# A change to a kernel

A Trainium2 kernel in raw Bass. Each change is traced through the code before it is run; then its result is given, and at the end why.

## The inputs

The reference program's inputs, by name, type and shape:

~~~text
x: float32 [32, 128, 128]
ctx_1024: float32 [32, 77, 128]
L0_xattn_Wq: float32 [128, 128]
L0_xattn_bq: float32 [128]
L0_xattn_Wk: float32 [128, 128]
L0_xattn_bk: float32 [128]
L0_xattn_Wv: float32 [128, 128]
L0_xattn_bv: float32 [128]
L0_xattn_Wo: float32 [128, 128]
L0_xattn_bo: float32 [128]
L0_ffn_Wg: float32 [8, 128]
L0_ffn_W1: float32 [8, 256, 128]
L0_ffn_b1: float32 [8, 256]
L0_ffn_W2: float32 [8, 256, 128]
L0_ffn_b2: float32 [8, 256]
L0_ffn_W3: float32 [8, 128, 256]
L0_ffn_b3: float32 [8, 128]
L1_xattn_Wq: float32 [128, 128]
L1_xattn_bq: float32 [128]
L1_xattn_Wk: float32 [128, 128]
L1_xattn_bk: float32 [128]
L1_xattn_Wv: float32 [128, 128]
L1_xattn_bv: float32 [128]
L1_xattn_Wp: float32 [128, 128]
L1_xattn_bp: float32 [128]
L1_ffn_rW: float32 [128, 8]
L1_ffn_rb: float32 [8]
L1_ffn_W1: float32 [8, 128, 512]
L1_ffn_b1: float32 [8, 512]
L1_ffn_W2: float32 [8, 512, 128]
L1_ffn_b2: float32 [8, 128]
L1_ffn_sW1: float32 [2, 128, 512]
L1_ffn_sb1: float32 [2, 512]
L1_ffn_sW2: float32 [2, 512, 128]
L1_ffn_sb2: float32 [2, 128]
~~~

## The kernel

This version passes the check below. Parts that the changes do not touch are left out, as marked.

~~~python
import numpy as np
import concourse.bass as bass
from concourse import mybir
from contextlib import ExitStack
F32 = mybir.dt.float32
F32R = mybir.dt.float32r
BF16 = mybir.dt.bfloat16
F16 = mybir.dt.float16
I32 = mybir.dt.int32
ALU = mybir.AluOpType
ACT = mybir.ActivationFunctionType
AX = mybir.AxisListType
P = 128
NT = 32
NK = 77
H = 16
DH = P // H
HG = 4
NG = H // HG
# ... lines 20 to 22 left out
NPAIR = NT * TOPK
# ... lines 24 to 42 left out
NTOK = NT * P
# ... lines 44 to 47 left out
NGRP = NT // GT
CT = GT
NCH = NT // CT
NPS = CT * TOPK
HALF = H // 2
SPAN = HALF * NK
NCK = -(-SPAN // P)
# ... lines 55 to 68 left out
K_REV = K_H4 + HG
# ... lines 70 to 80 left out
def constants():
# ... lines 82 to 90 left out
    c[:, K_H4:K_REV] = i[:, None] // DH % HG == np.arange(HG)
# ... lines 92 to 128 left out
def value_pieces():
    out = []
    for h in range(HALF):
        for c in range(NCK):
            f0, f1 = max(h * NK, c * P), min((h + 1) * NK, (c + 1) * P)
            if f0 < f1:
                b = 3 * (h // HG) + c - 2 * (h // HG)
                out.append((h, f0 - h * NK, f1 - h * NK, f0 - c * P, b * 32 + h % HG * DH))
# ... lines 137 to 143 left out
def spread_constants():
    c = np.zeros((P, D_N), np.float32)
    k, f = np.arange(P), np.arange(P)
    for t in range(GT):
        for b in range(6):
            for r in range(P):
                h = (P * chunk_of(b) + r) // NK
                if h // HG == b // 3:
                    at = (t * 6 + b) * 32 + t * HG + h % HG
                    c[r, [at, at + 16]] = 1.0
        src = 32 * (f // 32) + HG * t + f % 32 // DH
        c[:, D_X + t * P:D_X + (t + 1) * P] = k[:, None] == src[None, :]
    return c
def after(eng, sem, count):
    if isinstance(count, int) and count <= 0:
        return
    eng.wait_ge(sem, count)
# ... lines 161 to 177 left out
W_R1 = W_P1 + P
W_N = W_R1 + E
def build(nc, a, out):
    ctx = ExitStack()
    with ctx:
        sems = {}
        def S(name):
            if name not in sems:
                sems[name] = ctx.enter_context(nc.semaphore(name))
            return sems[name]
        def sb(name, shape, dt=F32):
            return ctx.enter_context(nc.sbuf_tensor(name, shape, dt))
        x_sb = sb("x_sb", [P, NT, P])
        xa = sb("xa", [P, NT, TOPK, ROW])
        ids = sb("ids", [P, NPAIR], I32)
        w_all = sb("w_all", [P, NWB * WMAX])
        w_blk = [w_all[:, i * WMAX:(i + 1) * WMAX] for i in range(NWB)]
        w_sh = sb("w_sh", [P, WSC])
        sb2 = sb("sb2", [P, 1])
        cst = sb("cst", [P, K_N])
        wa = sb("wa", [P, W_N])
        wq0, wk0, wv0, wo0 = (wa[:, i:i + P] for i in (W_Q0, W_K0, W_V0, W_O0))
        wq1, wk1, wv1, wp1 = (wa[:, i:i + P] for i in (W_Q1, W_K1, W_V1, W_P1))
        wr = [wa[:, i:i + E] for i in (W_R0, W_R1)]
        qk_col = wa[:, 0:4]
        bias = sb("bias", [P, 6, P])
        rb = sb("rb", [P, E])
        tri = sb("tri", [P, P], BF16)
        pairm = sb("pairm", [P, P], BF16)
        same = sb("same", [P, P], BF16)
        ones_b = sb("ones_b", [P, 1], BF16)
        ones_row = sb("ones_row", [1, P])
        ones_3 = sb("ones_3", [3, NK], BF16)
        parts = sb("parts", [3, 3, P], BF16)
        rest = sb("rest", [3, P])
        bias_3 = sb("bias_3", [3, P], BF16)
        ident = cst[:, K_ID:K_TRI]
        warm = sb("warm", [P, P])
        kvm_all = sb("kvm_all", [P, NT * KVC])
        wide = [sb(f"wide{g}", [P, 512]) for g in range(NG)]
        smax = sb("smax", [P, H])
        sm = sb("sm", [P, SPAN + NCK * P])
        kf4 = sb("kf4", [P, GT * NK])
        rden = sb("rden", [P, P])
        nd = sb("nd", [P, 3, GT * P])
        cxm = sb("cxm", [P, 3, GT * H])
        lent = [sb(f"lent{i}", [P, 1024])[:] for i in range(2)]
        lg = sb("lg", [P, NT, E])
        lg2 = sb("lg2", [P, CT, E])
        eqs = sb("eqs", [P, CT, E])
        top = sb("top", [P, TOPK, CT])
        first = sb("first", [P, TOPK, CT])
        high_ = [sb(f"high{i}", [P, CT], I32) for i in range(2)]
        oh = sb("oh", [P, NT, TOPK, E], BF16)
        delta = [sb(f"delta{i}", [P, CT]) for i in range(2)]
        exd = [sb(f"exd{i}", [P, CT]) for i in range(2)]
        wsum = sb("wsum", [P, CT])
        gate = [xa[:, :, c, P + 1:P + 2].rearrange("p t o -> p (t o)") for c in range(TOPK)]
        csum = sb("csum", [P, NCH, P], BF16)
        down_m = sb("down_m", [P, P], BF16)
        vals = sb("vals", [P, 3], BF16)
        left = sb("left", [P, NGRP])
        big = sb("big", [P, 1])
        odd = sb("odd", [P, 1])
        needs = sb("needs", [P, NGRP + 1], BF16)
        class_ = sb("class_", [P, NGRP], BF16)
        order_ = sb("order_", [P, 2 * NGRP])
        place = sb("place", [P, 1])
        halved = sb("halved", [P, 1])
        halves_ = sb("halves_", [P, 1], BF16)
        small_ = sb("small_", [P, 1])
        place1 = sb("place1", [P, 1])
        place2 = sb("place2", [P, 1])
        at1 = sb("at1", [P, NB], BF16)
        at2 = sb("at2", [P, NB], BF16)
        read_by = sb("read_by", [P, 1], BF16)
        late = sb("late", [P, 1], BF16)
        row_at = sb("row_at", [1, NB])
        upto = sb("upto", [1, NB])
        low = sb("low", [1, NYB])
        low_i = sb("low_i", [1, NYB], I32)
        e_i = sb("e_i", [1, 3, NB], I32)
        tail_i = sb("tail_i", [1, E], I32)
# ... lines 261 to 270 left out
        xeT_all = sb("xeT_all", [P, NT * P])
# ... lines 272 to 274 left out
        ctx_all = xeT_all[:, 0:NT * NK]
        dcst = xeT_all[:, NT * NK:NT * NK + D_N]
        pT = [[w[:] for w in ws] for ws in (wide, hS)]
        kblk = [[b[i][:].rearrange("p c n -> p (c n)")[:, k * HG * NK:(k + 1) * HG * NK]
# ... lines 279 to 293 left out
        quads = [ctx.enter_context(nc.psum_tensor(f"quad{i}", [P, 2048], F32)) for i in range(2)]
        pairs = [q[:, i * 1024:(i + 1) * 1024] for q in quads for i in range(2)]
        bank = [p[:, i * 512:(i + 1) * 512] for p in pairs for i in range(2)]
        nums_ = [p[:].rearrange("p (t c) -> p t c", t=GT) for p in pairs]
# ... lines 298 to 305 left out
        def value_stage(u):
            at = V_STAGE + u % 2 * GT * P
            return w_all[0:NK, at:at + GT * P]
        def kvm(g):
            return kvm_all[:, g * GT * KVC:(g + 1) * GT * KVC].rearrange("p (t c) -> p t c", t=GT)
        def unit_columns(n):
            return (3, NCK - 3)[n % 2] * P
# ... lines 313 to 343 left out
        def _(sp):
# ... lines 345 to 348 left out
            def contexts(t0, t1, name):
                sp.dma_start(ctx_all[:, t0 * NK:t1 * NK].rearrange("d (t k) -> d t k", k=NK),
# ... lines 351 to 365 left out
            contexts(NEARLY * GT, NT, f"ctx_in{NEARLY}")
            inputs(NEARLY * GT, NT, f"x_in{NEARLY}")
# ... lines 368 to 379 left out
            def routed(l):
# ... lines 381 to 388 left out
                def block_rows(u, r=None):
# ... lines 390 to 393 left out
                    if u == u0 + NFRONT:
                        sp.wait_ge(S(f"rows{l}"), TOPK * 16 * (NT - GT))
# ... lines 396 to 425 left out
                    if u + AHEAD < u1:
                        block_rows(u + AHEAD)
                    for g in range(G_READ):
                        if u - u0 == slots_for(g) + 1:
                            for k in range(NYB):
                                sp.wait_ge(S(f"y_out{k}"), landed(u0 + slots_for(g), k))
                            results(l, g)
                    for g in range(G_STORED if l else 0):
                        if u - u0 == slots_for(g) + 6:
                            sp.wait_ge(S("combined"), NGRP + g + 1)
                            stored_group(sp, g)
                    i = u - u1 + NYB
                    if l and i >= 0:
                        if i == 0:
                            sp.wait_ge(S("low_set"), 1)
                        counts.append(sp.value_load(low_i[0:1, i:i + 1], min_val=16, max_val=2 * 16 * 2 * NQ))
                if l:
                    for k in range(NYB):
                        sp.wait_ge(S(f"y_out{k}"), counts[k])
                    results(l, G_READ)
                for k in range(NYB):
                    sp.wait_ge(S(f"y_out{k}"), landed(u1, k))
                for g in range(G_READ + l, NGRP):
                    results(l, g)
            def results(l, g):
                for c, name in ((0, "low_in"), (1, "high_in")):
                    r = c * NTOK + g * GT * P
                    sp.dma_start(xa[:, GT * g:GT * (g + 1), c, 0:P],
                                 y_dram[l][r:r + GT * P, :].rearrange("(t p) d -> p t d", p=P))\
                        .then_inc(S(f"{name}{g}"), 16)
            routed(0)
            routed(1)
            sp.wait_ge(S("stored"), 16 * NGRP)
        @block.gpsimd
        def _(pool):
            g = nc.gpsimd
            g.memset(half4[:], -0.5).then_inc(S("pool_const"), 1)
            g.memset(ebase[:], float(np.exp(1.0))).then_inc(S("pool_const"), 1)
            g.memset(ones_row[:], 1.0).then_inc(S("pool_const"), 1)
            g.memset(mark[:], 0.0).then_inc(S("sorted"), 1)
            g.memset(w_all[:, 0:2 * GT * VB], 0.0).then_inc(S("pool_const"), 1)
            g.memset(sm[:, 2 * SPAN:SPAN + NCK * P], 0.0).then_inc(S("pool_const"), 1)
            for i in range(2):
                g.memset(kvm_all[:].rearrange("p (t c) -> p t c", t=NT)[:, i::2, P:P + 1], 1.0).then_inc(S("pool_const"), 1)
            pool.wait_ge(S("pool_const"), 7)
            links = [0]
            def link(ins):
                links[0] += 1
                ins.then_inc(S("pool_link"), 1)
                pool.wait_ge(S("pool_link"), links[0])
            def inverse_std(l, w, name, u):
                pool.wait_ge(S(f"{name}_var"), NGRP * l + u + 1)
                if name == "ln" and l == 0:
                    after(pool, S("xn_ready0"), u)
                link(g.tensor_scalar(ve4[w][:], mv4[w][:, :, 1], EPS, None, ALU.add))
                link(g.tensor_tensor(rstd4[w][:], ve4[w][:], half4[:], ALU.pow))
                link(g.tensor_tensor(nmr4[w][:], mv4[w][:, :, 0], rstd4[w][:], ALU.mult))
                g.tensor_scalar(nmr4[w][:], nmr4[w][:], -1.0, None, ALU.mult).then_inc(S(f"{name}_norm"), 1)
            def gate_exp(l, c):
                k = NCH * l + c
                pool.wait_ge(S("delta"), k + 1)
                if k == 0:
                    pool.wait_ge(S("ids_in"), 16)
                hi, ts = high_[c % 2], slice(c * CT, (c + 1) * CT)
                to = ids[:].rearrange("p (t c) -> p t c", c=TOPK)
                for i, op in ((0, ALU.add), (1, ALU.subtract)):
                    g.tensor_tensor(xa[:, ts, i, P].bitcast(I32), to[:, ts, i], hi[:], op).then_inc(S("ids_set"), 1)
                g.tensor_tensor(exd[c % 2][:], ebase[:], delta[c % 2][:], ALU.pow).then_inc(S("gexp"), 1)
            def scatter(l, c, a_, b):
                pool.wait_ge(S("slots"), NCH * l + c + 1)
                pool.wait_ge(S("ids_set"), TOPK * (NCH * l + c + 1))
                if l == 1:
                    pool.wait_ge(S("xe_ready1"), 2 * (c + 1))
                for j in range(a_, b):
                    i = NPS * c + j
                    g.indirect_dma_start(xs_dram[l], bass.IndirectOffsetOnAxis(ap=slot_i[:, i:i + 1], axis=0),
                                         xa[:, GT * c + j // TOPK, j % TOPK, :], None)\
                        .then_inc(S("rows_last" if c == U_LAST else f"rows{l}"), 16)
            def attention0():
                def residual_bias(u):
                    pool.wait_ge(S("xn_ready0"), u + 1)
                    pool.wait_ge(S("bias0_ready"), 1)
                    xg = x_sb[:, GT * u:GT * (u + 1), :]
                    g.tensor_tensor(xg, xg, bias[:, 0, :].unsqueeze(1).to_broadcast([P, GT, P]), ALU.add)\
                        .then_inc(S("x_bias0"), 1)
                def keys(u):
                    pool.wait_ge(S("kf_ready"), u + 1)
                    after(pool, S("s_done"), GT * (u - 1))
                    for t in range(GT):
                        last = g.tensor_tensor(kblk[u % 2][t].rearrange("p (h k) -> p h k", h=HG),
                                               kf4[:, t * NK:(t + 1) * NK].unsqueeze(1).to_broadcast([P, HG, NK]),
                                               cst[:, K_H4:K_REV].unsqueeze(2).to_broadcast([P, HG, NK]), ALU.mult)
                    last.then_inc(S("kblk_ready"), 1)
                for v in range(-1, NGRP):
# ... lines 520 to 531 left out
                    if v == -1:
                        g.tensor_copy(kvm_all[:].rearrange("p (t c) -> p t c", t=NT)[:, :, P + H:KVC],
                                      cst[:, K_H16:K_H4].unsqueeze(1).to_broadcast([P, NT, H])).then_inc(S("kvm_const"), 1)
# ... lines 535 to 577 left out
            def rows_sorted(l):
                pool.wait_ge(S("xs_padded"), 16 * (l + 1) * E)
                pool.wait_ge(S(f"rows{l}"), TOPK * 16 * (NT - GT))
# ... lines 581 to 589 left out
        def _(act):
# ... lines 591 to 598 left out
            act.wait_ge(S("pool_const"), 7)
# ... lines 600 to 605 left out
            def keep_input(u):
                act.wait_ge(S("lne_norm"), u + 1)
                for t in range(GT):
                    last = normed(1, t, xa[:, GT * u + t, :, 0:P],
                                  x_sb[:, GT * u + t, :].unsqueeze(1).to_broadcast([P, TOPK, P]))
# ... lines 611 to 618 left out
            def context_values(g):
                act.wait_ge(S("cx_vals"), g + 1)
                copy_out(kvm(g)[0:NK, :, 0:P], bank[2 + g % 2][0:NK, :].rearrange("k (t d) -> k t d", t=GT))\
                    .then_inc(S("cx_v"), 1)
            def context_exp(g):
                act.wait_ge(S("cx_sub"), g + 1)
                s_.activation(cxk[g][0:NK, :], cxk[g][0:NK, :], ACT.Exp).then_inc(S("cx_exp"), 1)
            def attention0():
                def exps(T, gs):
                    for gr in gs:
                        G = NG * T + gr
                        act.wait_ge(S("t_done"), G + 1)
                        after(act, S("pvn_done"), T - 1)
                        n = unit_columns(gr)
                        s_.activation(pT[T % 2][gr][:, 0:n], bank[4 + gr % 2][:, 0:n], ACT.Exp, scale=SCALE)\
# ... lines 634 to 646 left out
                def key_features(u):
                    act.wait_ge(S("k_done"), u + 1)
                    after(act, S("kblk_ready"), u)
                    s_.activation(kf4[:], bank[7][:, 0:GT * NK], ACT.Identity, bias=qk_col[:, 1:2])\
                        .then_inc(S("kf_ready"), 1)
                def values_kept(u):
# ... lines 653 to 656 left out
                    copy_out(value_stage(u), bank[7 if u else 5][0:NK, :]).then_inc(S("v_kept"), 1)
# ... lines 658 to 669 left out
                for T in range(-GT, NT):
# ... lines 671 to 820 left out
        def _(dve):
            v = nc.vector
            links = [0]
            def link(ins):
                links[0] += 1
                ins.then_inc(S("route"), 1)
                dve.wait_ge(S("route"), links[0])
            def choose(l, c, k):
                ts = slice(c * CT, (c + 1) * CT)
                def over_e(ap):
                    return ap.unsqueeze(2).to_broadcast([P, CT, E])
                rev = cst[:, K_REV:K_BASE].unsqueeze(1).to_broadcast([P, CT, E])
# ... lines 833 to 838 left out
                link(v.reduce_max(top[:, k, :], src, AX.X))
                link(v.tensor_tensor(eqs[:], src, over_e(top[:, k, :]), ALU.is_equal))
                link(v.tensor_tensor(eqs[:], eqs[:], rev, ALU.mult))
                link(v.reduce_max(first[:, k, :], eqs[:], AX.X))
                link(v.tensor_tensor(oh[:, ts, k, :], rev, over_e(first[:, k, :]), ALU.is_equal))
                if k == 1:
                    after(dve, S("gexp"), NCH * l + c - 1)
                    link(v.tensor_tensor(delta[c % 2][:], top[:, 1, :], top[:, 0, :], ALU.subtract))
                    link(v.tensor_tensor(top[:, 0, :], first[:, 0, :], first[:, 1, :], ALU.is_lt))
                    v.tensor_scalar(high_[c % 2][:], top[:, 0, :], float(NTOK), None, ALU.mult).then_inc(S("delta"), 1)
            def sums(l, c):
                n = NPS * E
                dve.wait_ge(S("colsum"), NCH * l + c + 1)
                v.tensor_copy(csum[0:n, c, :], rank_bank(l)[0:n, 0:1].to_broadcast([n, P])).then_inc(S("csum"), 1)
# ... lines 853 to 861 left out
            def slots(l, c):
# ... lines 863 to 866 left out
                link(v.tensor_tensor(posn[:, 0:n, :], rank_bank(l)[:, 0:n * E].rearrange("p (c e) -> p c e", e=E),
                                     cst[:, K_BASE:K_DOWN].unsqueeze(1).to_broadcast([P, n, E]), ALU.add))
                link(v.tensor_tensor(posn[:, 0:n, :], posn[:, 0:n, :], oh[:, ts, :, :].rearrange("p t c e -> p (t c) e"),
                                     ALU.mult))
                link(v.reduce_sum(slot[:, 0:n], posn[:, 0:n, :], AX.X))
# ... lines 872 to 876 left out
            def list_classes(l):
                dve.wait_ge(S("counts"), l + 1)
                link(v.tensor_tensor(left[:], list_bank(l)[:, E:E + NGRP], cst[:, K_LEV:K_LEV + 1].to_broadcast([P, NGRP]),
                                     ALU.subtract))
                link(v.tensor_single_scalar(big[:], left[:, NGRP - 1:NGRP], float(P), ALU.is_gt))
                link(v.scalar_tensor_tensor(needs[:, 1:NGRP + 1], left[:], 0.0, big[:].to_broadcast([P, NGRP]),
                                            ALU.is_gt, ALU.mult))
                v.scalar_tensor_tensor(odd[:], left[:, NGRP - 1:NGRP], 0.0, big[:], ALU.is_gt, ALU.subtract)
                v.tensor_tensor(class_[:], needs[:, 1:NGRP + 1], needs[:, 0:NGRP], ALU.subtract)
                v.tensor_single_scalar(late[:], left[:, NGRP - 2:NGRP - 1], float(BLK), ALU.is_lt)
                v.tensor_single_scalar(read_by[:], left[:, G_READ:G_READ + 1], 0.0, ALU.is_gt).then_inc(S("list_made"), 1)
            def list_halves(l):
# ... lines 889 to 893 left out
                link(v.reduce_sum(place[:], order_[:], AX.X))
# ... lines 895 to 898 left out
                link(v.tensor_tensor(at1[:], cst[:, K_BIGS:K_SMALLS], place[:].to_broadcast([P, NB]), ALU.is_equal))
            def list_slots(l):
# ... lines 901 to 904 left out
                v.tensor_tensor(at2[:], cst[:, K_SMALLS:K_SPARE], place2[:].to_broadcast([P, NB]), ALU.is_equal)
# ... lines 906 to 917 left out
            def low_counts():
                need = list_bank(1)[0:1, 64 + 3 * NB:64 + 4 * NB]
                link(v.tensor_tensor(upto[:], need, cst[0:1, K_AFTER:K_N], ALU.mult))
                link(v.reduce_max(low[:], upto[:].rearrange("p (j k) -> p k j", k=NYB), AX.X))
                v.tensor_scalar(low_i[:], low[:], 16.0, None, ALU.max).then_inc(S("low_set"), 1)
            def routed(l):
# ... lines 924 to 939 left out
                def outputs(u):
# ... lines 941 to 944 left out
                    v.tensor_tensor(y, down_bank(u)[:, 0:n * P].rearrange("p (t d) -> p t d", t=n),
                                    w_blk[u % NWB][:, ycol:ycol + P].unsqueeze(1).to_broadcast([P, n, P]), ALU.add)\
                        .then_inc(S("y_sum"), 1)
                    if l == 1:
                        dve.wait_ge(S("y_sum"), u + 1)
                        v.tensor_tensor(y, y, xr[u % NXR][:, 0:n, P + 1:P + 2].to_broadcast([P, n, P]), ALU.mult)\
# ... lines 951 to 1005 left out
                xg = x_sb[:, GT * g:GT * (g + 1), :]
                v.tensor_tensor(xg, xg, xa[:, GT * g:GT * (g + 1), c, 0:P], ALU.add).then_inc(S(done), 1)
            def moments(l, w, name, u):
                for t in range(GT):
                    last = v.bn_stats(bns[w][:, t, :], x_sb[:, GT * u + t, :])
                link(last)
                if name == "ln" and l == 0:
                    after(dve, S("ln_norm"), u)
                for t in range(GT):
                    last = v.bn_aggr(mv4[w][:, t, :], bns[w][:, t, :])
                last.then_inc(S(f"{name}_var"), 1)
            def heads(ap):
                return ap.rearrange("p (h d) -> p h d", d=DH)
            def context_shift(g):
                k = heads(bank[g % 2][0:NK, :])
                dve.wait_ge(S("cx_keys"), g + 1)
                after(dve, S("cx_sub"), g)
                link(v.reduce_max(cxm[0:NK, 0, :], k, AX.X))
                v.tensor_tensor(heads(cxk[g][0:NK, :]), k, cxm[0:NK, 0, :].unsqueeze(2).to_broadcast([NK, GT * H, DH]),
                                ALU.subtract).then_inc(S("cx_sub"), 1)
            def context_soft(g, step):
                cx = heads(cxk[g][0:NK, :])
                if step == 0:
                    dve.wait_ge(S("cx_exp"), g + 1)
                    after(dve, S("cx_soft"), g)
                    link(v.reduce_sum(cxm[0:NK, 1, :], cx, AX.X))
                if step == 1:
                    link(v.reciprocal(cxm[0:NK, 2, :], cxm[0:NK, 1, :]))
                if step == 2:
                    v.tensor_tensor(cx, cx, cxm[0:NK, 2, :].unsqueeze(2).to_broadcast([NK, GT * H, DH]), ALU.mult)\
                        .then_inc(S("cx_soft"), 1)
            def context_kept(g):
                got = pairs[3][:].rearrange("p (b c) -> p b c", b=2)[:, :, 0:2 * (P + 1)]\
                    .rearrange("p b (t c) -> p b t c", t=2)
                kv = kvm(g).rearrange("p (b t) c -> p b t c", b=2)
                dve.wait_ge(S("kvp_done"), g + 1)
                v.tensor_tensor(kv[:, :, :, 0:P], got[:, :, :, 0:P],
                                cst[:, K_BD:K_H16].unsqueeze(1).unsqueeze(1).to_broadcast([P, 2, 2, P]), ALU.mult)
                v.tensor_tensor(kv[:, :, :, P:P + H],
# ... lines 1045 to 1060 stand in the diff
                    dve.wait_ge(S("nd_kept"), GT * u + t + 1)
                    before = nd[:, 1, 0:P] if t == 1 else rden[:]
                    link(v.tensor_tensor(rden[:], before, nd[:, 1, t * P:(t + 1) * P], ALU.add))
                def inverse_sums(u):
                    add_sums(u, 3)
                    v.reciprocal(rden[:], rden[:]).then_inc(S("rden"), 1)
                def logits(u):
                    dve.wait_ge(S("logit_done0"), u + 1)
                    v.tensor_copy(lg[:, GT * u:GT * (u + 1), :], bank[logit_bank(u)][:, 0:GT * E].rearrange("p (t e) -> p t e", e=E))\
                        .then_inc(S("lg_ready"), 1)
                    dve.wait_ge(S("lg_ready"), u + 1)
                def output(u):
                    dve.wait_ge(S("rdx_done"), u + 1)
                    v.tensor_tensor(oT0, nd[:, u % 2 * 2, :], bank[rdx_bank(u)][:], ALU.mult).then_inc(S("o_ready0"), 1)
                def residual(u):
                    dve.wait_ge(S("proj_done0"), u + 1)
                    dve.wait_ge(S("x_bias0"), u + 1)
                    v.tensor_tensor(tiles(u), tiles(u), bank[proj_bank(u)][:].rearrange("p (t d) -> p t d", t=GT), ALU.add)\
                        .then_inc(S("x_added0"), 1)
                    dve.wait_ge(S("x_added0"), u + 1)
                def first_window(v_, s):
                    if s == 0 and live(v_ - 3):
                        gates(0, v_ - 3)
                    if s == 2 and live(v_ - 1):
                        output(v_ - 1)
                    if s == 3 and live(v_ - 1):
                        residual(v_ - 1)
                def second_window(v_, s):
                    if s == 0 and live(v_ - 3):
                        slots(0, v_ - 3)
                    if s == 0 and live(v_ - 1):
                        inverse_sums(v_ - 1)
                    if s == 3 and live(v_ - 1):
                        moments(0, 1, "lne", v_ - 1)
                    if s == (3 if v_ < 0 else 1) and live(v_ + 2):
                        dve.wait_ge(S(f"x_in{min(v_ + 2, NEARLY)}"), 16)
                        moments(0, 0, "ln", v_ + 2)
                    if s == 1 and live(v_ - 2):
                        logits(v_ - 2)
                    if s == 2 and live(v_ - 2):
                        choose(0, v_ - 2, 0)
                        choose(0, v_ - 2, 1)
                    if s == 3 and live(v_ - 2):
                        sums(0, v_ - 2)
                    if s > 1 and live(v_):
                        add_sums(v_, s - 1)
                def key_bias():
                    b = bias[0:3, 3, :]
                    v.memset(ones_3[:], 1.0)
                    link(v.tensor_copy(parts[:, 0, :], b))
                    link(v.tensor_tensor(rest[:], b, parts[:, 0, :], ALU.subtract))
                    link(v.tensor_copy(parts[:, 1, :], rest[:]))
                    link(v.tensor_tensor(rest[:], rest[:], parts[:, 1, :], ALU.subtract))
                    link(v.tensor_copy(parts[:, 2, :], rest[:]))
                    for k in range(3):
                        link(v.tensor_tensor(parts[:, k, :], parts[:, k, :], cst[0:3, K_ID + k:K_ID + k + 1].to_broadcast([3, P]),
                                             ALU.mult))
                    link(v.tensor_tensor(bias_3[:], parts[:, 0, :], parts[:, 1, :], ALU.add))
                    v.tensor_tensor(bias_3[:], bias_3[:], parts[:, 2, :], ALU.add).then_inc(S("bias0_ready"), 1)
                link(v.memset(warm[:], 0.0))
                dve.wait_ge(S("x_in0"), 16)
                moments(0, 0, "ln", 0)
                dve.wait_ge(S("cst_in"), 16)
                v.memset(ones_b[:], 1.0).then_inc(S("dve_const"), 1)
                link(v.memset(needs[:, 0:1], 0.0))
                v.tensor_copy(tri[:], cst[:, K_TRI:K_PAIR]).then_inc(S("dve_const"), 1)
                v.tensor_copy(pairm[:], cst[:, K_PAIR:K_SAME]).then_inc(S("dve_const"), 1)
                v.tensor_copy(same[:], cst[:, K_SAME:K_BD]).then_inc(S("dve_const"), 1)
                v.tensor_copy(down_m[:], cst[:, K_DOWN:K_LEV]).then_inc(S("dve_const"), 1)
                v.tensor_copy(vals[:], cst[:, K_VAL:K_BIGS]).then_inc(S("dve_const"), 1)
                dve.wait_ge(S("head_in"), 16)
                v.tensor_copy(rden[:], qk_col[:, 2:3].to_broadcast([P, P])).then_inc(S("bv_wide"), 1)
                dve.wait_ge(S("kvm_const"), 1)
# ... lines 1134 to 1143 stand in the diff
                        dve.wait_ge(S("bias_in0"), 32)
                        v.tensor_tensor(bias[:, 0, :], bank[6][:, 0:P], bias[:, 1, :], ALU.add)\
                            .then_inc(S("bias0_ready"), 1)
                    if T == 2:
                        key_bias()
                inverse_sums(U_LAST)
                gates(0, U_LAST - 2)
                slots(0, U_LAST - 2)
                output(U_LAST)
                v.tensor_copy(rden[:], qk_col[:, 3:4].to_broadcast([P, P])).then_inc(S("bv_wide"), 1)
                residual(U_LAST)
                moments(0, 1, "lne", U_LAST)
                logits(U_LAST - 1)
                choose(0, U_LAST - 1, 0)
                choose(0, U_LAST - 1, 1)
                sums(0, U_LAST - 1)
                context_shift(0)
                gates(0, U_LAST - 1)
                slots(0, U_LAST - 1)
                context_shift(1)
                logits(U_LAST)
                choose(0, U_LAST, 0)
                choose(0, U_LAST, 1)
                sums(0, U_LAST)
                context_shift(2)
                region_tails(0)
                list_classes(0)
                gates(0, U_LAST)
                slots(0, U_LAST)
                list_halves(0)
                context_shift(3)
                list_slots(0)
                list_rows(0)
                context_shift(4)
                dve.wait_ge(S("bv_done"), 2)
                dve.wait_ge(S("bias_in1"), 16 * 3)
                v.tensor_tensor(bias[:, 5, :], bank[5][:, 0:P], bias[:, 5, :], ALU.add).then_inc(S("bias1_ready"), 1)
                for g in range(5, NGRP):
# ... lines 1182 to 1187 left out
            def over_d(ap):
                return ap.unsqueeze(2).to_broadcast([P, GT * H, DH])
# ... lines 1190 to 1203 left out
            def with_bias(u):
                dve.wait_ge(S("xn_ready1"), u + 1)
                v.tensor_tensor(tiles(u), tiles(u), bias[:, 5, :].unsqueeze(1).to_broadcast([P, GT, P]), ALU.add)\
                    .then_inc(S("x_bias1"), 1)
            def query(u):
                dve.wait_ge(S("q1_done"), u + 1)
                link(v.tensor_tensor(qb4.rearrange("p (t d) -> p t d", t=GT),
                                     line_bank("query", u)[:].rearrange("p (t d) -> p t d", t=GT),
                                     bias[:, 2, :].unsqueeze(1).to_broadcast([P, GT, P]), ALU.add))
                link(v.reduce_max(fmax4[:], heads(qb4), AX.X))
                v.tensor_tensor(heads(qb4), heads(qb4), over_d(fmax4[:]), ALU.subtract).then_inc(S("f_sub"), 1)
# ... lines 1215 to 1221 left out
            def logits(u):
                dve.wait_ge(S("logit_done1"), u + 1)
                v.tensor_tensor(lg[:, GT * u:GT * (u + 1), :],
                                line_bank("logits", u)[:, 0:GT * E].rearrange("p (t e) -> p t e", e=E),
                                rb[:].unsqueeze(1).to_broadcast([P, GT, E]), ALU.add).then_inc(S("lg_ready"), 1)
                dve.wait_ge(S("lg_ready"), NGRP + u + 1)
            def output(u, steps=(0, 1)):
                def by_tile(ap):
                    return ap.rearrange("p (t h d) -> p t h d", t=GT, d=DH)
                def over(a, b):
                    return frec4[:, :, a:b].unsqueeze(3).to_broadcast([P, GT, H, DH])
# ... lines 1233 to 1294 left out
        def _(pe):
# ... lines 1296 to 1298 left out
            def turn(out_, in_):
                return nc.tensor.transpose(out_, in_, ident)
# ... lines 1301 to 1333 left out
                for k, (by1, by2) in enumerate(((vals[:, 0:1], vals[:, 0:1]), (vals[:, 1:2], vals[:, 2:3]),
                                                (ones_b[:], ones_b[:]), (read_by[:], read_by[:]),
                                                (late[:], late[:]))):
                    o_ = list_bank(l)[0:1, 64 + k * NB:64 + (k + 1) * NB]
                    mm(o_, by1, at1[:], start=True, stop=False)
                    last = mm(o_, by2, at2[:], start=False, stop=True)
                last.then_inc(S("list_summed"), 1)
            def context_values(g):
                after(pe, S("cx_v"), g - 1)
                for t in range(GT):
                    at = (GT * g + t) * NK
                    last = one(bank[2 + g % 2][0:NK, t * P:(t + 1) * P], ctx_all[:, at:at + NK], wv1)
                last.then_inc(S("cx_vals"), 1)
            def context_keys(g):
                after(pe, S("cx_sub"), g - 1)
                if g == 0:
                    pe.wait_ge(S("bias0_ready"), 2)
                mm(bank[g % 2][0:NK, :], ones_3[:], bias_3[:].unsqueeze(1).to_broadcast([3, GT, P]), start=True, stop=False)
                for t in range(GT):
                    at = (GT * g + t) * NK
                    last = mm(bank[g % 2][0:NK, t * P:(t + 1) * P], ctx_all[:, at:at + NK], wk1,
                              start=False, stop=(t == GT - 1))
                last.then_inc(S("cx_keys"), 1)
            def context_product(g):
                pe.wait_ge(S("cx_soft"), g + 1)
                after(pe, S("kvm_ready"), g)
                for t in range(GT):
                    at = t // 2 * 512 + t % 2 * (P + 1)
                    last = one(pairs[3][:, at:at + P + 1], cxk[g][0:NK, t * P:(t + 1) * P],
                               kvm(g)[0:NK, t, 0:P + 1])
                last.then_inc(S("kvp_done"), 1)
            def attention0():
                def tile(ap, t):
                    return ap[:, t * P:(t + 1) * P]
                def busy(n, reps, b=3):
                    for _ in range(n):
                        one(bank[b][:, 0:reps * P], warm[:], warm[:].unsqueeze(1).to_broadcast([P, reps, P]))
                def score(T):
                    u, t = divmod(T, GT)
# ... lines 1373 to 1379 stand in the diff
                    last.then_inc(S("s_done"), 1)
# ... lines 1381 to 1387 stand in the diff
                        for i in range(unit_columns(gr) // P):
                            last = turn(tile(bank[4 + gr % 2], i), tile(sm[:, gr // 2 * SPAN:], 3 * (gr % 2) + i))
                        last.then_inc(S("t_done"), 1)
                def weights_of(T, gr, i):
                    c = chunk_of(3 * (gr % 2) + i)
                    return tile(pT[T % 2][gr // 2 * 2 + c // 3], c % 3)
                def weighted(T):
                    u, t = divmod(T, GT)
                    pe.wait_ge(S("exp_done"), NG * (T + 1))
                    if t == 0:
                        pe.wait_ge(S("vm_ready"), vm_count(u + 1))
                        if u == 0:
                            pe.wait_ge(S("vm_ready_a"), 16 * NVA)
                    for i in range(3):
                        for gr in range(NG):
                            r = slice(32 * gr, 32 * gr + 32)
                            at = (gr * 3 + i) * 32
                            last = mm(weighted_at[r, u % 2, :], vm(u, t)[:, at:at + 32], weights_of(T, gr, i),
                                      start=(i == 0), stop=(i == 2))
                    last.then_inc(S("pvn_done"), 1)
                def summed(T):
                    u, t = divmod(T, GT)
                    if T == 0:
                        pe.wait_ge(S("dcst_in"), 16)
                    pe.wait_ge(S("exp_done"), NG * (T + 1))
                    for i in range(3):
                        for gr in range(NG):
                            r = slice(32 * gr, 32 * gr + 32)
                            at = (t * 6 + gr % 2 * 3 + i) * 32
                            mm(weighted_at[r, 1 - u % 2, :], dcst[:, at:at + 32], weights_of(T, gr, i), start=(i == 0), stop=(i == 2))
                def logits(u):
                    pe.wait_ge(S("xeT_ready0"), u + 1)
                    for t in range(GT):
                        last = one(bank[logit_bank(u)][:, t * E:(t + 1) * E], tile(xeT0, t), wr[0])
                    last.then_inc(S("logit_done0"), 1)
                def expand(u):
                    pe.wait_ge(S("rden"), u + 1)
                    if u != U_LAST:
                        after(pe, S("lg_ready"), u)
                    for t in range(GT):
                        last = one(tile(bank[rdx_bank(u)], t), dcst[:, D_X + t * P:D_X + (t + 1) * P], rden[:])
                    last.then_inc(S("rdx_done"), 1)
                def kept_turned(u):
# ... lines 1431 to 1433 left out
                    for t in range(GT):
                        last = turn(tile(bank[kept_bank(u)], t), xa[:, GT * u + t, 0, 0:P])
                    last.then_inc(S("xeT_done0"), 1)
                def keys(u):
                    after(pe, S("qT_ready"), u)
                    if u == 0:
                        pe.wait_ge(S("head_in"), 16)
                    pe.wait_ge(S(f"ctx_in{min(u, NEARLY)}"), 16)
                    one(bank[7][:, 0:GT * NK], wk0, ctx_all[:, u * GT * NK:(u + 1) * GT * NK])\
                        .then_inc(S("k_done"), 1)
                def values(u):
                    pe.wait_ge(S("kf_ready"), u + 1)
                    if u == 0:
                        pe.wait_ge(S("wa_in"), 16)
                    for t in range(GT):
                        at = (GT * u + t) * NK
                        last = one(tile(bank[7 if u else 5], t)[0:NK, :], ctx_all[:, at:at + NK], wv0)
                    last.then_inc(S("v_done"), 1)
                def input_turned(u):
                    if u == 0:
                        pe.wait_ge(S("cst_in"), 16)
                    else:
                        pe.wait_ge(S("v_kept"), u + 1)
                    for t in range(GT):
                        if u == 0 and t < GT - 1:
                            pe.wait_ge(S("xn_tile"), t + 1)
                        else:
                            pe.wait_ge(S("xn_ready0"), u + 1)
                        last = turn(tile(bank[7], t), tile(xn0, t))
                    last.then_inc(S("xnT_done0"), 1)
                def query(u):
                    pe.wait_ge(S("xnT_ready0"), u + 1)
                    one(bank[7][:], wq0, xnT0).then_inc(S("q_done0"), 1)
                def project(u):
                    pe.wait_ge(S("o_ready0"), u + 1)
                    for t in range(GT):
                        last = one(tile(bank[proj_bank(u)], t), tile(oT0, t), wo0)
                    last.then_inc(S("proj_done0"), 1)
                pe.wait_ge(S("route"), 1)
                busy(3, 4)
                for T in range(-GT, NT):
# ... lines 1475 to 1482 stand in the diff
                        busy(1, 4, 6)
                    if s == 1 and live(v - 2):
                        logits(v - 2)
                    if s == 2 and live(v + 1):
                        input_turned(v + 1)
# ... lines 1488 to 1493 stand in the diff
                        busy(1, 4, 6)
                    if s == 0 and live(v + 1):
                        keys(v + 1)
                    if s == 1 and live(v + 1):
                        values(v + 1)
                    if s == 2 and live(v - 1):
                        project(v - 1)
                    if T == -2:
                        busy(1, 2)
                    if s == 2 and live(v + 1):
                        query(v + 1)
                    if T == -2:
                        busy(1, 2)
                    if s == 3 and live(v - 2):
                        ranks(0, v - 2)
                    if live(v):
                        summed(T)
                        weighted(T)
                    if s == 0 and live(v - 2):
                        kept_turned(v - 2)
                    if s == 1 and live(v - 1):
                        expand(v - 1)
                    if T == -3:
                        pe.wait_ge(S("bv_wide"), 1)
                        one(bank[6][:, 0:P], rden[:], wo0).then_inc(S("bv_done"), 1)
# ... lines 1519 to 1525 stand in the diff
                project(U_LAST)
                logits(U_LAST - 1)
                context_keys(1)
                context_values(0)
                context_values(1)
                column_sums(0, U_LAST - 1)
                ranks(0, U_LAST - 1)
                kept_turned(U_LAST)
                context_values(2)
                logits(U_LAST)
                context_keys(2)
                context_values(3)
                pe.wait_ge(S("slots"), U_LAST)
                column_sums(0, U_LAST)
                ranks(0, U_LAST)
                pe.wait_ge(S("bv_wide"), 2)
                one(bank[5][:, 0:P], rden[:], wp1).then_inc(S("bv_done"), 1)
                list_order(0)
                context_keys(3)
                list_smalls(0)
                context_values(4)
                list_found(0)
                for g in range(4, NGRP):
                    context_keys(g)
                    if live(g + 1):
                        context_values(g + 1)
            def routed(l):
                nc_ = (NC0, NC1)[l]
                nu = UP // P
                u0, u1 = l * NB, (l + 1) * NB
                def h_count(u):
                    return NC0 * NB * l + nc_ * (u - u0)
                def turn_x(u):
                    pe.wait_ge(S(f"xr_in{u % NXR}"), 16 * (u // NXR + 1))
                    after(pe, S("xT_ready"), u)
                    if l == 0:
                        after(pe, S("y_sum"), u - 3)
                    for t in range(tiles_of(u)):
                        last = turn(rows_bank(u)[:, t * P:(t + 1) * P], xr[u % NXR][:, t, 0:P])
# ... lines 1565 to 1616 left out
            def tile(ap, t):
                return ap[:, t * P:(t + 1) * P]
# ... lines 1619 to 1640 left out
            def shared_turn(u):
# ... lines 1642 to 1644 left out
                for t in range(GT):
                    last = turn(tile(bank[7], t), tile(yS[u % 2], t))
                last.then_inc(S("sT_done"), 1)
            def turns(to, src, name):
                for t in range(GT):
                    last = turn(tile(to, t), src(t))
# ... lines 1651 to 1755 left out
def kernel(**inputs):
# ... lines 1757 to 1777 left out
    pp, tt, cc = np.ogrid[:P, :NT, :TOPK]
# ... lines 1779 to 1790 left out
    out = nc.dram_tensor("out", (NT, P, P), F32, kind="ExternalOutput").ap()
# ... lines 1792 to 1794 left out
~~~

## The check

Each version is built for the chip and then run in the instruction-level simulator with its race detector on. The run must end, and the outputs must be finite and agree with the reference within bounds. A version can fail by a data race, a semaphore race, a deadlock, NaN or inf, wrong values, a read of memory that it has not written, or a refusal by the build. The simulator fills memory that was never written with NaN and refuses most reads of bytes that still belong to an earlier tile.

## Change 1, to the kernel above

~~~diff
--- before.py
+++ after.py
@@ -1045,16 +1045,20 @@
                                 cst[:, K_H16:K_H4].unsqueeze(1).unsqueeze(1).to_broadcast([P, 2, 2, H]),
                                 got[:, :, :, P:P + 1].to_broadcast([P, 2, 2, H]), ALU.mult).then_inc(S("kvm_ready"), 1)
             def attention0():
-                scores = quads[0][:].rearrange("q (b c) -> q b c", b=NG)[:, :, 0:HG * NK]\
-                    .rearrange("q b (h k) -> q b h k", h=HG)
-                maxima = smax[:].rearrange("q (b h) -> q b h", b=NG)
-                def score_max(T):
+                def scores(ab):
+                    return pairs[ab].rearrange("q (b c) -> q b c", b=2)[:, :, 0:HG * NK]\
+                        .rearrange("q b (h k) -> q b h k", h=HG)
+                def maxima(ab):
+                    return smax[:, ab * HALF:(ab + 1) * HALF].rearrange("q (b h) -> q b h", b=2)
+                def score_max(T, ab):
                     dve.wait_ge(S("s_done"), T + 1)
-                    link(v.reduce_max(maxima, scores, AX.X))
-                def score_sub(T):
-                    after(dve, S("t_done"), NG * T)
-                    v.tensor_tensor(sm[:, 0:2 * SPAN].rearrange("q (b h k) -> q b h k", b=NG, k=NK), scores,
-                                    maxima.unsqueeze(3).to_broadcast([P, NG, HG, NK]), ALU.subtract).then_inc(S("s_sub"), 1)
+                    link(v.reduce_max(maxima(ab), scores(ab), AX.X))
+                def score_sub(T, ab):
+                    after(dve, S("t_done"), NG * (T - 1) + 2 * ab + 2)
+                    if ab == 1 and T > 0:
+                        dve.wait_ge(S("t_done"), NG * T)
+                    v.tensor_tensor(sm[:, ab * SPAN:(ab + 1) * SPAN].rearrange("q (b h k) -> q b h k", b=2, k=NK), scores(ab),
+                                    maxima(ab).unsqueeze(3).to_broadcast([P, 2, HG, NK]), ALU.subtract).then_inc(S("s_sub"), 1)
                 def tiles(u):
                     return x_sb[:, GT * u:GT * (u + 1), :]
                 def add_sums(u, t):
@@ -1134,10 +1138,12 @@
                 for T in range(-GT, NT):
                     v_, s = divmod(T, GT)
                     if live(v_):
-                        score_max(T)
+                        score_max(T, 0)
+                        score_sub(T, 0)
                     first_window(v_, s)
                     if live(v_):
-                        score_sub(T)
+                        score_max(T, 1)
+                        score_sub(T, 1)
                     second_window(v_, s)
                     if T == -2:
                         dve.wait_ge(S("bv_done"), 1)
@@ -1373,7 +1379,7 @@
                     if t == 0:
                         pe.wait_ge(S("qT_ready"), u + 1)
                         pe.wait_ge(S("kblk_ready"), u + 1)
-                    after(pe, S("s_sub"), T)
+                    after(pe, S("s_sub"), 2 * T)
                     for gr in range(NG):
                         r = slice(32 * gr, 32 * gr + 32)
                         last = one(bank[gr][:, 0:HG * NK], tile(qT4[u % 2], t)[r, :], kblk[u % 2][t][r, :])
@@ -1381,7 +1387,7 @@
                 def turns(T, gs):
                     for gr in gs:
                         G = NG * T + gr
-                        pe.wait_ge(S("s_sub"), T + 1)
+                        pe.wait_ge(S("s_sub"), 2 * T + gr // 2 + 1)
                         after(pe, S("exp_done"), G - 1)
                         if gr == 1:
                             after(pe, S("nd_kept"), T)
@@ -1475,8 +1481,6 @@
                     v, s = divmod(T, GT)
                     if T == -3:
                         busy(1, 2)
-                    if 0 <= T + 1 < NT:
-                        score(T + 1)
                     if live(v):
                         turns(T, (0, 1))
                     if T in (0, 1):
@@ -1488,6 +1492,8 @@
                     if s == 3 and live(v - 2):
                         after(pe, S("x_added0"), v)
                         column_sums(0, v - 2)
+                    if 0 <= T + 1 < NT:
+                        score(T + 1)
                     if live(v):
                         turns(T, (2, 3))
                     if T in (0, 1):
@@ -1519,7 +1525,7 @@
                         pe.wait_ge(S("dve_const"), 6)
                         busy(1, 2)
                 expand(U_LAST)
-                pe.wait_ge(S("s_sub"), NT)
+                pe.wait_ge(S("s_sub"), 2 * NT)
                 pe.wait_ge(S("bias_in0"), 32)
                 context_keys(0)
                 kept_turned(U_LAST - 1)
~~~

### Trace

1. The hunks, in order.
 - DVE helpers: `scores`, `maxima`, `score_max` and `score_sub` now take `ab`. Half 0 is `pairs[0]` (banks 0-1), `smax[:, 0:8]` and `sm[:, 0:SPAN]`. Half 1 is `pairs[1]` (banks 2-3), `smax[:, 8:16]` and `sm[:, SPAN:2*SPAN]`. Each half increments `s_sub`, so it rises by two per tile.
 - DVE loop: half 0 max and subtract come before `first_window`, half 1 after it.
 - PE `score`: waits `s_sub` >= 2T instead of T.
 - PE `turns`: waits `2 * T + gr // 2 + 1` instead of T+1.
 - PE loop: `score(T + 1)` moves from before `turns(T, (0, 1))` to just before `turns(T, (2, 3))`.
 - PE tail: waits `2 * NT` (64) instead of NT.

2. Sizes. `H = 16`, so HALF = 8. NK = 77, so SPAN = 616 and NCK = ceil(616/128) = 5. `sm` has 616 + 640 = 1256 columns. `pairs[ab]` is 1024 fp32 columns, two banks of 512; `(b c)` with b=2 and 0:308 gives 4 heads of 77 per bank. The output view of 616 columns as (2, 4, 77) matches, and `maxima(ab)` is [P, 2, 4]. The one tensor input from PSUM per instruction is `scores(ab)`; `smax` is in SBUF. The operands are legal for VectorE: the Trainium skill's PSUM page allows at most one PSUM tensor input, and there is one.

3. `score(T)` against readers of banks 0-3. PE overwrites banks for tile T once `s_sub` reaches 2T, which is after both subtracts of tile T-1. T=0: count 0, skipped; nothing has yet been read there by `score_max`. T=1: waits 2. T=31: waits 62. The subtract of each half follows its `link(v.reduce_max(...))`, so both reads of each bank are complete. No bank conflict here.

4. `smax` reuse: `score_max(T, 0)` waits `s_done` >= T+1, and the PE made that increment after `s_sub` >= 2T, so the earlier subtracts that read `smax` have completed. That closes for both halves.

5. Moved `score(T + 1)`: can it deadlock? At trip T, PE passes `turns(T, (0, 1))`, which needs `s_sub` >= 2T+1, then `score(T + 1)`, which needs 2T+2. DVE reaches 2T+2 after `first_window(T)`. At s=2 that holds `output(v-1)`, which needs `rdx_done` from `expand(v-1)` at the end of the s=1 trip, already issued. At s=3 it holds `residual(v-1)`, which needs `proj_done0` from the s=2 trip, and `x_bias0` from Pool. PE's s=3 `after(pe, S("x_added0"), v)` needs that same residual, which precedes `score_sub(T, 1)` and does not need PE's later work. `score_max(T, 1)` needs `s_done` T+1, from the prior PE trip. No cycle on the printed lines; the ACT loop is only partly printed.

6. What does each turn read? `tile(sm[:, gr // 2 * SPAN:], 3 * (gr % 2) + i)`, with `unit_columns(gr) // P` trips, 3 for even gr and 2 for odd.
 - gr=0: tiles 0-2, `sm` columns 0-384.
 - gr=1: tiles 3-4, columns 384-640.
 - gr=2: 616-1000.
 - gr=3: 1000-1256, the last 24 being the pad that Pool zeroes with `sm[:, 2 * SPAN:SPAN + NCK * P]`.
 So gr=1 runs 24 columns past SPAN, into 616-640, which are head 8's first 24 scores, written by `score_sub(T, 1)`.

7. Reuse across tiles. `score_sub(T, 0)` writes 0-616, last read by gr 0 and 1 of T-1; its wait is NG*(T-1)+2, both of them done. T=1 waits 2; T=31 waits 122. `score_sub(T, 1)` writes 616-1232, read by gr 1, 2 and 3 of T-1; its wait is NG*(T-1)+4 = NG*T, and the added `dve.wait_ge(S("t_done"), NG * T)` is the same count. Reuse from T-1 is closed.

8. Same tile: is the overlap in 616-640 ordered between gr=1 of T and `score_sub(T, 1)`? The gr=1 turn waits `2 * T + 1 // 2 + 1` = 2T+1, which only says half 0 is done. The writer waits `t_done` >= 4T, but the gr=1 turn of T raises it to 4T+2. Neither wait covers the other. The other waits on gr=1, `exp_done` G-1 and `nd_kept` T, concern earlier units; neither derives from half 1 of tile T. `score(T + 1)`, which waits 2T+2, is issued after `turns(T, (0, 1))`, so it cannot hold them back. DVE's `s_done` wait is T+1, already met before the turn.
 Before the change the wait was `s_sub` >= T+1 on the single full-width subtract, which covered columns 616-640. That cover is gone. For T=0: PE at `s_sub` = 1 reads 512-640 while DVE does `score_max(0, 1)` and then writes 616-1232. For T=5: reader waits 11, writer waits `t_done` 20 and the turn raises it to 22. For T=31 the same. It is an unordered read and write on every tile.

9. Does the value matter? Zero weights apply: `spread_constants` sets a weight only if `h // HG == b // 3`, and rows past 616 in chunk 4 give h=8, 8//4=2, which is neither 0 nor 1. So stale finite values would be harmless through the denominator. On T=0, however, the printed writers of columns 616-640 are only `score_sub`, so an early turn reads NaN fill, Exp keeps it, and 0 times NaN spoils the sums. That depends on PE being ahead; the max and subtract that DVE still has to do make it likely. The race itself does not depend on it.

10. Remaining places. PE's final `s_sub` wait of 64 equals 2 * 32 increments, so `context_keys(0)` writes bank 0 after all subtracts. Increments of `s_sub` come only from DVE on the printed lines, in order, so intermediate counts name a definite half.

11. Weighing: deadlock, bank reuse and counts close. The unordered access to `sm[:, 616:640]` between PE's second turn and DVE's half-1 subtract is present on every schedule from T=0 on. NaN from the same columns on tile 0 is a possible companion symptom, depending on timing. The forecast is that the race detector reports a data race on `sm`.

Verdict before the run: it fails with a data race (chance of passing: 4 in 100).

### Result

The version produced NaN or inf.

~~~text
NonfiniteError: quad1 has 3072 nan elements, 9.375%
~~~

## Trying a fix

Steps 6, 8 and 9 found it. The 3072 NaN are 24 partitions (`sm[:, 616:640]` turned) by 128 columns of `bank[5][:, 0:256]` in quad1, 9.375% of 32768. The gr=1 wait must cover `score_sub(T, 1)`; gr=0 can keep the early count.

~~~diff
--- before.py
+++ after.py
@@ -1388,5 +1388,5 @@
                     for gr in gs:
                         G = NG * T + gr
-                        pe.wait_ge(S("s_sub"), 2 * T + gr // 2 + 1)
+                        pe.wait_ge(S("s_sub"), 2 * T + min(gr, 1) + 1)
                         after(pe, S("exp_done"), G - 1)
                         if gr == 1:
~~~

The counts become 2T+1 for gr=0 and 2T+2 for the others, so every turn follows the writers of its columns. The new risk is a cycle: gr=1 now waits for `first_window`. That window needs PE work of earlier trips only, and `score_sub(T, 1)` needs `t_done` 4T and `s_done` T+1, both set earlier. In the passing kernel gr=0 already waited past that window. Left-out lines keep some doubt. Chance of passing: 91 in 100.

The patched version passed the check.

The run confirms that the patched version passes the check, on the simulator and not on a chip. The patch cures the fault by adding the missing order. It gives up the early start of the gr=1 turn, and gr=0 keeps its own. The first tile of gr=1, columns 384 to 512, is all half 0, so a wait placed before the second tile alone would also do; that was not run.

## Why change 1 failed

A 128-column tile may be turned only after every subtract that writes any of its columns, not just after that of the half in which the tile begins. In the passing kernel a single full-width subtract and `s_sub` >= T+1 protected those columns.

On a chip (not run) the order is equally missing. Finite leftovers meet zero weights in `dcst`; leftovers whose Exp is inf or NaN would spoil tile 0. The rule comes from the code and the message.

The trace in hindsight. The cause was reached in steps 6, 8 and 9; the ranking in step 11 failed. Step 11 called NaN a "possible companion symptom, depending on timing", although step 9 had found it likely that PE is ahead, and it called the race present on every schedule, so the race was assumed to be reported first.

Step 11 did not weigh the timing of tile 0. `after(pe, S("exp_done"), G - 1)` and `after(pe, S("nd_kept"), T)` are both skipped there. A DVE reduce over 616 PSUM elements per partition and its `link` wait stand between PE's release and the subtract that writes those columns. Step 9 followed the NaN through the turn and Exp to the sums, but step 11 did not use that the NaN is already in the transpose's output, where the check reports it before Exp or any weight applies.

The unordered pair of step 8 is real in the printed waits, but no run shows the detector reporting it. The patched version does not have it: the gr=1 turn waits for `s_sub` >= 2T+2. The counts of steps 6, 7 and 8 stand when recounted.

To carry over. When a producer is split into parts but its reader takes tiles that need not end where a part ends, check which parts each tile touches and order its read after all of them. Then follow the first trip: where those columns are still unwritten, the NaN may be reported before the race.
